# A change to a kernel

A Trainium2 kernel in raw Bass. Each change is traced through the code before it is run; then its result is given, and at the end why.

## The inputs

From the reference program:

~~~python
kernel_name = 'mk_conv_attn_hybrid_d4_conv_nchw256_r2_aa7cbd'
~~~

The reference program's inputs, by name, type and shape:

~~~text
x: float32 [4, 128, 32, 32]
L0_conv_gn_gamma: float32 [128]
L0_conv_gn_beta: float32 [128]
L0_conv_qkv_w: float32 [384, 128]
L0_conv_qkv_b: float32 [384]
L0_conv_proj_w: float32 [128, 128]
L0_conv_proj_b: float32 [128]
L1_conv_w_out: float32 [128, 128]
L1_conv_b_out: float32 [128]
L2_attn_w_qkv: float32 [128, 768]
L2_attn_w_out: float32 [256, 128]
L2_attn_b_out: float32 [128]
L2_ffn_Wr: float32 [128, 8]
L2_ffn_br: float32 [8]
L2_ffn_W1: float32 [8, 128, 128]
L2_ffn_b1: float32 [8, 128]
L2_ffn_g1: float32 [8, 128]
L2_ffn_be1: float32 [8, 128]
L2_ffn_m1: float32 [8, 128]
L2_ffn_v1: float32 [8, 128]
L2_ffn_W2: float32 [8, 128, 128]
L2_ffn_b2: float32 [8, 128]
L2_ffn_g2: float32 [8, 128]
L2_ffn_be2: float32 [8, 128]
L2_ffn_m2: float32 [8, 128]
L2_ffn_v2: float32 [8, 128]
L2_ffn_Wo: float32 [8, 128, 128]
L2_ffn_bo: float32 [8, 128]
L3_attn_g_in_w: float32 [384, 128]
L3_attn_g_in_b: float32 [384]
L3_attn_g_out_w: float32 [128, 128]
L3_attn_g_out_b: float32 [128]
L3_attn_t_in_w: float32 [384, 128]
L3_attn_t_in_b: float32 [384]
L3_attn_t_out_w: float32 [128, 128]
L3_attn_t_out_b: float32 [128]
L3_attn_fus_w1: float32 [256, 256]
L3_attn_fus_b1: float32 [256]
L3_attn_fus_w2: float32 [128, 256]
L3_attn_fus_b2: float32 [128]
L3_attn_ffn_w1: float32 [256, 128]
L3_attn_ffn_b1: float32 [256]
L3_attn_ffn_w2: float32 [128, 256]
L3_attn_ffn_b2: float32 [128]
L3_attn_gn_g: float32 [128]
L3_attn_gn_b: float32 [128]
L3_attn_fn_g: float32 [128]
L3_attn_fn_b: float32 [128]
L3_ffn_W_gat: float32 [128, 16]
L3_ffn_att_src: float32 [4, 4]
L3_ffn_att_dst: float32 [4, 4]
L3_ffn_b_gat: float32 [16]
L3_ffn_ln_gamma: float32 [16]
L3_ffn_ln_beta: float32 [16]
L3_ffn_W1: float32 [4, 128, 256]
L3_ffn_b1: float32 [4, 256]
L3_ffn_W2: float32 [4, 256, 128]
L3_ffn_b2: float32 [4, 128]
L3_ffn_edge_index: int32 [2, 524288]
~~~

## The kernel

This version passes the check below. Parts that the changes do not touch are left out, as marked.

~~~python
import itertools
from contextlib import ExitStack, contextmanager
import concourse.bass as bass
from concourse import mybir
F32 = mybir.dt.float32
BF16 = mybir.dt.bfloat16
I32 = mybir.dt.int32
ALU = mybir.AluOpType
ACT = mybir.ActivationFunctionType
AX = mybir.AxisListType
P = 128
B, IMG = 4, 32
N = IMG * IMG
NT = N // P
M = B * N
MT = M // P
BANK = 512
NC2 = N // BANK
ROW = 32
E1, E2 = 8, 4
# ... lines 21 to 24 left out
SERIAL = itertools.count()
# ... lines 26 to 29 left out
        sems = [c.enter_context(nc.semaphore(f"{n}_{next(SERIAL)}")) for n in names]
# ... lines 31 to 47 left out
        nc.all_engine_barrier(sem_only=True)
    nc.all_engine_barrier(sem_only=True)
def sbuf(nc, name, shape, dt):
    return nc.sbuf_tensor(f"{name}_{next(SERIAL)}", shape, dt)
def psum(nc, name, shape, dt):
    return nc.psum_tensor(f"{name}_{next(SERIAL)}", shape, dt)
# ... lines 54 to 61 left out
    def __init__(self, engine, sem):
        self.engine, self.sem, self.count = engine, sem, 0
    def add(self, instruction):
        instruction.then_inc(self.sem, 1)
        self.count += 1
# ... lines 67 to 72 left out
    def __init__(self, sem, each):
        self.sem, self.each = sem, each
    def wait(self, engine, b, count=None):
        engine.wait_ge(self.sem, b * self.each + (self.each if count is None else count))
class Bank:
    def __init__(self, psum, ready, off):
        self.psum, self.ready, self.off = psum, ready, off
# ... lines 80 to 92 left out
    def __init__(self, *programs):
        self.programs = [[start, start, program] for start, program in programs]
# ... lines 95 to 102 left out
def affine(nc, on_act, out, in_, scale=1.0, bias=0.0, func=ACT.Identity):
    if on_act:
        return nc.scalar.activation(out, in_, func, bias=bias, scale=scale)
    return nc.vector.tensor_scalar(out, in_, scale, bias, ALU.mult, ALU.add)
def product_pass(nc, ps, n, product, evacuate, by="ad"):
# ... lines 108 to 119 left out
        def _(act):
            for i in share["a"]:
                act.wait_ge(ready, i + 1)
                evacuate(True, i, ps[:, i % ring]).then_inc(by_act, 1)
        @block.vector
        def _(dve):
            for i in share["d"]:
                dve.wait_ge(ready, i + 1)
                evacuate(False, i, ps[:, i % ring]).then_inc(by_dve, 1)
def turn_tiles(nc, ps, ident, pairs, combine=None):
    def product(i, bank):
        for k, tile in enumerate(pairs[i][0]):
            last = nc.tensor.transpose(bank[0:tile.shape[1], k * P:(k + 1) * P], tile, ident[:])
        return last
# ... lines 134 to 144 left out
        link(nc.gpsimd.affine_select(out=out, in_=out, compare_op=compare, fill=fill, base=base,
                                     pattern=pattern, channel_multiplier=1))
# ... lines 147 to 155 left out
        link(nc.gpsimd.affine_select(out=view, in_=view, compare_op=ALU.is_ge, fill=0.0,
                                     base=size - 1, pattern=high, channel_multiplier=-1))
# ... lines 158 to 170 left out
        for part in range(3):
# ... lines 172 to 186 left out
C_G_IN = C_MOE + 80
C_G_OUT, C_T_IN, C_T_OUT, C_FUS1, C_FFN1, C_B1 = C_G_IN + 3, C_G_IN + 4, C_G_IN + 7, C_G_IN + 8, C_G_IN + 10, C_G_IN + 12
# ... lines 189 to 194 left out
        ps = c.enter_context(psum(nc, "ps_w", [P, 8, BANK], F32))
        rows = [(C_GN_G, w["L0_conv_gn_gamma"]), (C_GN_B, w["L0_conv_gn_beta"]), (C_QKV_B, w["L0_conv_qkv_b"]),
                (C_PROJ_B, w["L0_conv_proj_b"]), (C_L1_B, w["L1_conv_b_out"])]
# ... lines 198 to 233 left out
            def _(pool):
                nc.gpsimd.memset(table[:], 0.0).then_inc(cleared, 1)
                make_constants(nc, k, linker(pool, made))
            @block.sync
            def _(sp):
                for out, in_ in straight:
                    sp.dma_start(out, in_).then_inc(loaded, 16)
                sp.wait_ge(loaded, 16 * (len(straight) + len(sources) + n_row_loads))
# ... lines 242 to 260 left out
            def _(act):
                for j in range(2):
                    v = C_MOE + E1 * (4 + 5 * j)
                    nc.scalar.activation(k.bn[:, j, 0, :], k.cols[:, v:v + E1], ACT.Sqrt,
                                         bias=k.eps[:, 1:2]).then_inc(scaled, 1)
# ... lines 266 to 293 left out
        ps = c.enter_context(psum(nc, "gn_ps", [P, BANK], F32))
        block, chained, ready, averaged, rooted = c.enter_context(stage(nc, "chained", "moments", "averaged", "rooted"))
# ... lines 296 to 318 left out
        def _(pe):
            pe.wait_ge(ready, 1)
            nc.tensor.matmul(ps[:, 0:2], mean_matrix[:], s[:, 0:2], start=True, stop=True).then_inc(averaged, 1)
        @block.scalar
        def _(act):
            act.wait_ge(ready, 2)
            nc.scalar.activation(s[:, 6:7], s[:, 5:6], ACT.Sqrt, bias=k.eps[:, 0:1]).then_inc(rooted, 1)
def layer_norm(nc, k, x, out, gamma=None, beta=None, ps=None, turned=None):
    with ExitStack() as c:
        stats = c.enter_context(sbuf(nc, "ln_stats", [P, NT, 6], F32))
        s = c.enter_context(sbuf(nc, "ln_s", [P, NT, 2], F32))
        block, chained, collected, ready, rooted, normed, half_ready, turned_ready, off = c.enter_context(stage(
            nc, "chained", "collected", "variance", "rooted", "normed", "half_ready", "turned_ready", "off"))
        HALF = NT // 2
# ... lines 333 to 375 left out
STACK = 96
WIDTH = {16: 32, 32: 64}
VISIT = {16: 2, 32: 2}
# ... lines 379 to 412 left out
        def _(sp):
            for j in range(2):
                sp.wait_ge(split, j + 1)
                sp.dma_start(k.parts_dram[j].rearrange("s p n -> p s n"), parts[:, j]).then_inc(k.parted, 16)
# ... lines 417 to 419 left out
        for r, part in enumerate(blocks[j]):
# ... lines 421 to 427 left out
        def _(sp):
            start_stacks(sp, k, hd, 0)
        @block.scalar
        def _(act):
            start_stacks(act, k, hd, 1)
def dense_attention(nc, k, hd, o_cm, bias, w_out, finish, beside=None):
# ... lines 434 to 439 left out
    steps = [(g * share + j, m) for g in range(groups) for m in range(NT) for j in range(share)]
# ... lines 441 to 463 left out
    RING = 3
# ... lines 465 to 611 left out
            def carry_off(g):
                dve.wait_ge(mixed_ready, (ends[g] + 1) // visit)
                for n in range(NC2):
                    nc.vector.tensor_copy(rows_of_group(den, g, n),
                                          O[width * n + 32:width * (n + 1), :]).then_inc(off_by_dve, 1)
# ... lines 617 to 646 left out
            def _(pool):
                beside.split(pool, edges_loaded, edges_linked, edges_coded)
            @block.sync
            def _(sp):
                beside.load(sp, edges_loaded)
                beside.store(sp, edges_folded, edges_stored)
# ... lines 653 to 665 left out
    nc.all_engine_barrier(sem_only=True)
SPREAD = 5
def local_attention(nc, k, K, H, q, shifted_k, shifted_v, place, spread, w_out, out, mask=None, mirrored=False,
# ... lines 669 to 675 left out
    GR = SPREAD * H
    HALF = NT // 2
# ... lines 678 to 683 left out
        parts = c.enter_context(sbuf(nc, "loc_parts", [P, NT, groups, 3 * GR], BF16))
# ... lines 685 to 701 left out
            def half(x, u):
                return x[:, HALF * u:HALF * (u + 1)]
            def grouped(u):
                return half(att, u).rearrange("p t (g r) -> p (t g) r", r=GR)
            def part(i, u):
                return half(parts, u)[:, :, :, i * GR:(i + 1) * GR].rearrange("p t g r -> p (t g) r")
# ... lines 708 to 737 left out
                def _(pool):
                    nc.gpsimd.memset(padded[:], 0.0).then_inc(zeroed, 1)
# ... lines 740 to 860 left out
                def _(sp):
                    start_stacks(sp, k, next_stacks, 0)
                @block.scalar
                def _(act):
                    start_stacks(act, k, next_stacks, 1)
# ... lines 866 to 893 left out
def chunk(a, n, size=BANK):
    return a[:, n * size:(n + 1) * size]
def turn_image(nc, k, ps, x, out, combine=None):
    pairs = [([x[:, t, :] if len(x.shape) == 3 else chunk(x, t, P) for t in range(u, u + 4)],
              out[:, u:u + 4, :] if len(out.shape) == 3 else
              chunk(out, u // 4).rearrange("p (k n) -> p k n", n=P)) for u in range(0, NT, 4)]
    turn_tiles(nc, ps, k.ident, pairs, combine)
# ... lines 901 to 903 left out
        def _(act):
            for out, in_ in pairs[1::2]:
                nc.scalar.copy(out, in_).then_inc(by_act, 1)
        @block.vector
        def _(dve):
            for out, in_ in pairs[0::2]:
                nc.vector.tensor_copy(out, in_).then_inc(by_dve, 1)
# ... lines 911 to 923 left out
            def _(pool):
                nc.gpsimd.memset(k.stacks[STACK:STACK + 3, 1, 0:3], 1.0).then_inc(made, 1)
            @block.vector
            def _(dve):
                nc.vector.memset(k.stacks[STACK:STACK + 3, 1, 3:8], 1.0).then_inc(made, 1)
                nc.vector.memset(k.v_ext[:], 1.0).then_inc(made, 1)
# ... lines 930 to 935 left out
            def _(dve):
                nc.vector.memset(buffer[:], 0.0).then_inc(cleared, 1)
# ... lines 938 to 942 left out
        parts = c.enter_context(sbuf(nc, "l0_parts", [P, 2, 3, N], BF16))
# ... lines 944 to 957 left out
        ps = c.enter_context(psum(nc, "l0_ps", [P, 7, BANK], F32))
# ... lines 959 to 961 left out
def finish_attention(nc, k, b, x, edge_index):
    with ExitStack() as c:
        o_cm = c.enter_context(sbuf(nc, "l0_o", [P, N], F32))
        dense_attention(nc, k, 32, o_cm, k.cols[:, C_QKV_B + 2:C_QKV_B + 3], k.turned[:, 3, :],
# ... lines 966 to 968 left out
                        beside=EdgeSplit(nc, k, c, edge_index, b))
def local_attention_of_image(nc, k, b, x, pad):
    with ExitStack() as c:
        def sb(name, shape):
            return c.enter_context(sbuf(nc, name, shape, F32))
        group_norm(nc, k, x[:], pad[:, 2:2 + IMG, 2:2 + IMG], k.mean4, None, None)
        rows = BANK // IMG
# ... lines 976 to 978 left out
        def out(n, acc):
            return nc.vector.scalar_tensor_tensor(chunk(x, n), acc, k.cols[:, C_L1_B:C_L1_B + 1], chunk(x, n),
                                                  ALU.add, ALU.add)
# ... lines 982 to 987 left out
def linear_attention(nc, k, b):
    with ExitStack() as c:
        def sb(name, shape):
            return c.enter_context(sbuf(nc, name, shape, F32))
        G = 16
        t_tm, xn, xc = k.t_tm[:, b], sb("l2_xn", [P, NT, P]), sb("l2_xc", [P, N])
        kv, sq = sb("l2_kv", [P, NT, 4 * P]), sb("l2_sq", [P, NT, 4 * P])
        st = sb("l2_st", [P, NT, G])
        dots, mo, g = sb("l2_dots", [P, 2, P]), sb("l2_mo", [P, 2, P]), sb("l2_g", [P, P])
        ps = c.enter_context(psum(nc, "l2_ps", [P, 8, BANK], F32))
# ... lines 998 to 1054 left out
def mixture_weights(nc, k):
    with ExitStack() as c:
        feat = c.enter_context(sbuf(nc, "mw_feat", [P, N], F32))
        s = c.enter_context(sbuf(nc, "mw_s", [P, 2, NT], F32))
        ps = c.enter_context(psum(nc, "mw_ps", [P, 8, BANK], F32))
# ... lines 1060 to 1067 left out
        def product(i, bank):
# ... lines 1069 to 1075 left out
        with stage(nc, "chained", "exped") as (block, chained, exped):
            @block.vector
            def _(dve):
# ... lines 1079 to 1082 left out
                dve.wait_ge(exped, 1)
                link(nc.vector.tensor_reduce(s[:, 1], k.mix[:], AX.X, ALU.add))
                link(nc.vector.reciprocal(s[:, 1], s[:, 1]))
                link(nc.vector.tensor_tensor(k.mix[:], k.mix[:], s[:, 1].unsqueeze(2).broadcast_to([P, NT, E1]),
                                             ALU.mult))
            @block.scalar
            def _(act):
                act.wait_ge(chained, 2)
# ... lines 1091 to 1188 stand in the diff
    IN_GROUP = SHARE * NT
    STEPS = HEADS * NT
    VISIT, PROBS = 2, 4
    RING, HALVES = 2, 3
# ... lines 1193 to 1195 left out
    TURNS = 2 * STEPS
# ... lines 1197 to 1202 left out
    def __init__(self, nc, k, c):
        self.nc, self.k = nc, k
        def sb(name, shape, dt=F32):
            return c.enter_context(sbuf(nc, name, shape, dt))
# ... lines 1207 to 1217 left out
        self.parts, self.qk = sb("f_parts", [P, 3, N], BF16), sb("f_qk", [P, 2, N])
        self.lq, self.pads = sb("f_lq", [P, N]), sb("f_pads", [P, 2, N + 4])
        self.prod = sb("f_prod", [P, 2, N])
        self.rows, self.weighed = self.prod[0:self.ROWS, 0, :], self.prod[:].rearrange("p s (n q) -> p (s n) q", q=BANK)
# ... lines 1222 to 1224 left out
        self.hid, self.bent, self.straight = sb("f_hid", [P, 2, N]), sb("f_bent", [P, BANK]), sb("f_straight", [P, BANK])
        self.x2 = sb("f_x2", [P, NT, P])
# ... lines 1227 to 1261 left out
            def _(pe):
                nc.tensor.matmul(ps[:, 0:1], k.turned[:, k.t_g_out, :], k.cols[:, C_G_IN + 2:C_G_IN + 3], start=True,
                                 stop=True).then_inc(carried, 1)
        nc.all_engine_barrier(sem_only=True)
# ... lines 1266 to 1268 left out
        nc.all_engine_barrier(sem_only=True)
def fourth_layer_stream(nc, k, f, c):
    HD, HEADS, SHARE, GROUPS, IN_GROUP = f.HD, f.HEADS, f.SHARE, f.GROUPS, f.IN_GROUP
    STEPS, VISIT, PROBS, RING, HALVES, TURNS = f.STEPS, f.VISIT, f.PROBS, f.RING, f.HALVES, f.TURNS
    steps = [(b * HEADS + g * SHARE + j, m) for b in range(B) for g in range(GROUPS) for m in range(NT)
# ... lines 1274 to 1311 left out
    def semaphore(name):
        sem = c.enter_context(nc.semaphore(f"{name}_{next(SERIAL)}"))
        f.semaphores.append(sem.num)
        return sem
# ... lines 1316 to 1324 left out
    weighed, added = signal("weighed", 10), signal("added", 8)
# ... lines 1326 to 1330 left out
    dve_pre, dve_local, dve_tail, pool_pre, pool_tail = (
        semaphore(n) for n in ("dve_pre", "dve_local", "dve_tail", "pool_pre", "pool_tail"))
    x0 = Bank(side[:, 0], x0_ready, x0_off)
    x1 = Bank(side[:, 1], x1_ready, x1_off)
# ... lines 1335 to 1520 left out
        before, beside = starts(pre, local, tail)
# ... lines 1522 to 1656 left out
        def carry_off(group):
            act.wait_ge(mixed_ready, (last_step(group) + 1) // VISIT)
            if group >= 2:
                act.wait_ge(moved[group % 2], 16 * f.MOVES * (group // 2))
            nc.scalar.copy(f.raw[:, group % 2], O[:]).then_inc(o_off, 1)
        before, beside = starts(pre, local, tail)
# ... lines 1663 to 1684 left out
    def _(dve):
        link = linker(dve, parts_made)
# ... lines 1687 to 1709 left out
        def local(b):
            K, H = f.WINDOW, f.LOCAL_HEADS
# ... lines 1712 to 1791 left out
        before, beside = starts(pre, local, tail)
# ... lines 1793 to 1803 left out
    def _(pool):
# ... lines 1805 to 1844 left out
        def tail(b):
            xr, t_tm = f.xn[:, b % 3], k.t_tm[:, b]
# ... lines 1847 to 1873 left out
        before, beside = starts(pre, local, tail)
# ... lines 1875 to 1877 left out
    def _(sp):
        def pre(b):
            for j in range(2):
                yield 24 if j == 0 else 36
                split.wait(sp, b, j + 1)
                if b >= 2:
                    for loaded in stacked:
                        sp.wait_ge(loaded, 16 * f.LOADS * (b - 1))
                sp.dma_start(f.parts_dram[b % 2, j].rearrange("s p n -> p s n"), f.parts[:]).then_inc(parted.sem, 16)
# ... lines 1887 to 1889 left out
        def tail(b):
# ... lines 1891 to 1900 left out
            for h in range(HEADS):
                sp.dma_start(f.share_of[HD * h:HD * (h + 1), :],
                             f.inverse_dram[h].partition_broadcast(HD)).then_inc(share_in.sem, 16)
# ... lines 1904 to 1930 left out
        before, beside = starts(pre, local, tail)
# ... lines 1932 to 1934 left out
        for s in range(len(steps)):
# ... lines 1936 to 1940 left out
                    load_stacks(group + GROUPS)
            for n in range(NC2):
# ... lines 1943 to 1969 stand in the diff
BAND = MT // BANDS
SLOTS = 32
ALL = BANDS * SLOTS
FEAT = GH + GH * GE + GH
PIECE = EW // B
CLASSES = 8
# ... lines 1976 to 1981 left out
BY_CLASS, BY_OWNER = CLASSES * LIST, 16 * LIST
# ... lines 1983 to 2005 left out
class EdgeSplit:
    def __init__(self, nc, k, c, edge_index, i):
# ... lines 2008 to 2012 left out
        def sb(name, shape, dt=F32):
            return c.enter_context(sbuf(nc, name, shape, dt))
        self.raw = sb("es_raw", [P, 2, PIECE], I32)
        self.last, self.rest, self.t = sb("es_last", [P, PIECE]), sb("es_rest", [P, PIECE]), sb("es_t", [P, PIECE // 2])
        self.columns, self.candidates = sb("es_columns", [P, LAST_COLUMNS]), sb("es_candidates", [P, REST_COLUMNS])
        self.scratch, self.count = sb("es_scratch", [P, PIECE]), sb("es_count", [P, 2])
    def load(self, sp, loaded):
        for s in range(2):
            sp.dma_start(self.raw[:, s], self.ends[s]).then_inc(loaded, 16)
    def split(self, pool, loaded, linked, coded):
        nc, src, dst, last, rest = self.nc, self.raw[:, 0], self.raw[:, 1], self.last, self.rest
        link = linker(pool, linked)
        pool.wait_ge(loaded, 32)
# ... lines 2026 to 2033 left out
    def steps(self, dve, chained, coded, folded):
        nc, k = self.nc, self.k
        link = linker(dve, chained)
        dve.wait_ge(coded, 1)
        at = 0
# ... lines 2039 to 2042 left out
        at = 0
# ... lines 2044 to 2058 left out
    def store(self, sp, folded, stored):
# ... lines 2060 to 2070 left out
class FirstLists:
    def __init__(self, nc, k, c, r):
        self.nc, self.k, self.r = nc, k, r
        def sb(name, shape, dt=F32):
            return c.enter_context(sbuf(nc, name, shape, dt))
        self.columns, self.whole = sb("fl_columns", [P, B * LAST_COLUMNS]), sb("fl_whole", [P, 2, B * LAST_COLUMNS], I32)
        self.digits = sb("fl_digits", [P, 2, B * LAST_COLUMNS], BF16)
        self.x, self.list, self.scratch = sb("fl_x", [P, CANDIDATES]), sb("fl_list", [P, LIST]), sb("fl_s", [P, CANDIDATES])
    def load(self, sp, loaded):
        sp.dma_start(self.x[:], self.k.candidates_dram).then_inc(loaded, 16)
        sp.dma_start(self.columns[:], self.k.last_dram).then_inc(loaded, 16)
    def steps(self, dve, link, loaded, listed, left):
# ... lines 2083 to 2101 left out
    def store(self, sp, listed, left, stored):
# ... lines 2103 to 2112 left out
class ClassLists:
    def __init__(self, nc, k, c, r):
        self.nc, self.k = nc, k
        self.x, self.list, self.scratch = (c.enter_context(sbuf(nc, n, [P, w], F32)) for n, w in (
            ("cl_x", BY_CLASS), ("cl_list", LIST), ("cl_scratch", BY_CLASS)))
    def load(self, sp, loaded):
        for c in range(CLASSES):
            sp.dma_start(self.x[16 * c:16 * c + 16, :], spread_to_classes(self.k.lists[0], c)).then_inc(loaded, 16)
    def steps(self, dve, link, loaded, listed, left):
# ... lines 2122 to 2137 left out
    def store(self, sp, listed, left, stored):
        sp.wait_ge(listed, 1)
        sp.dma_start(self.k.lists[1], self.list[:]).then_inc(stored, 16)
        sp.wait_ge(left, 1)
        sp.dma_start(self.k.left_dram[:, LEFT_BY_CLASS:LEFT_BY_OWNER], self.x[:]).then_inc(stored, 16)
        sp.wait_ge(stored, 32)
OWNER_ROUNDS = 7
class OwnerLists:
    def __init__(self, nc, k, c, r):
        self.nc, self.k, self.r = nc, k, r
    def load(self, sp, loaded):
        for c in range(CLASSES):
            sp.dma_start(self.r.by_owner[16 * c:16 * c + 16, :], spread_to_owners(self.k.lists[1], c)).then_inc(loaded, 16)
    def steps(self, dve, link, loaded, listed, left):
        nc, k, x, found = self.nc, self.k, self.r.by_owner[:], self.r.found
# ... lines 2153 to 2160 left out
    def store(self, sp, listed, left, stored):
        pass
class OwnedSlots:
    def __init__(self, nc, k, c, r):
        self.nc, self.k, self.r = nc, k, r
        def sb(name, shape, dt=F32):
            return c.enter_context(sbuf(nc, name, shape, dt))
        self.scratch, self.banded = sb("os_scratch", [P, BY_OWNER]), sb("os_banded", [P, BANDS, LIST])
        self.code, self.f, self.whole = sb("os_code", [P, ALL]), sb("os_f", [P, 2, ALL]), sb("os_whole", [P, 2, ALL], I32)
    def load(self, sp, loaded):
        pass
    def steps(self, dve, link, loaded, listed, left):
        nc, k, x, found, banded = self.nc, self.k, self.r.by_owner[:], self.r.found, self.banded
# ... lines 2174 to 2180 left out
        nc.vector.tensor_copy(self.scratch[:, 0:1], found[:, 0:1]).then_inc(left, 1)
# ... lines 2182 to 2187 left out
        dve.wait_ge(left, 1)
        count_left(nc, k, link, banded[:].rearrange("p g n -> p (g n)"), self.scratch[:, 0:BANDS * LIST])
        nc.vector.tensor_copy(self.scratch[:, 0:1], found[:, 0:1]).then_inc(left, 1)
        yield
        dve.wait_ge(left, 2)
        decode(nc, k, link, self.code, self.f, self.whole, k.slot_from, k.slot_tile)
    def store(self, sp, listed, left, stored):
        sp.wait_ge(left, 1)
        sp.dma_start(self.k.left_dram[:, LEFT_BY_OWNER:LEFT_BANDED], self.r.by_owner[:]).then_inc(stored, 16)
        sp.wait_ge(left, 2)
        sp.dma_start(self.k.left_dram[:, LEFT_BANDED:LEFT], self.banded[:].rearrange("p g n -> p (g n)")).then_inc(stored, 16)
        sp.wait_ge(stored, 32)
# ... lines 2200 to 2213 left out
def count_laps(nc, k, link):
    rows, stored = k.laps[:, 0:1], k.laps[:, 1:2]
    link(nc.vector.tensor_scalar(k.laps[:, 2:3], rows, 1.0, 32.0, ALU.min, ALU.mult))
    link(nc.vector.tensor_scalar(k.laps[:, 3:4], rows, 4.0, 1.0, ALU.mult, ALU.add))
    link(nc.vector.tensor_tensor(rows, k.laps[:, 2:3], k.laps[:, 3:4], ALU.add))
    link(nc.vector.tensor_scalar(stored, stored, 1.0, float(WINDOWS - 1), ALU.min, ALU.mult))
    link(nc.vector.tensor_scalar(stored, stored, 1.0, None, ALU.add))
# ... lines 2221 to 2234 stand in the diff
        def _(pool):
            nc.gpsimd.iota(whole[:, 0:1], [[0, 1]], base=0, channel_multiplier=OWNED).then_inc(made, 1)
            nc.gpsimd.iota(k.tiles[:], [[1, MT]], base=1, channel_multiplier=0,
                           allow_small_or_imprecise_dtypes=True).then_inc(made, 1)
# ... lines 2239 to 2256 left out
    link(nc.vector.tensor_scalar(scratch, candidates, low, None, ALU.is_gt, ALU.add, accum_out=out))
# ... lines 2258 to 2262 left out
class Taking:
    def __init__(self, nc, k, e, c):
        self.nc, self.k, self.e = nc, k, e
        def sb(name, shape, dt=F32):
            return c.enter_context(sbuf(nc, name, shape, dt))
# ... lines 2268 to 2284 left out
    def exponents(self, act, g, shifted, exped):
        act.wait_ge(shifted, g + 1)
        self.nc.scalar.activation(self.n[:, 1], self.n[:, 1], ACT.Exp).then_inc(exped, 1)
        self.nc.scalar.activation(self.p[:], self.z[:], ACT.Exp).then_inc(exped, 1)
    def band(self, dve, link, g, packed, shifted, exped, banded):
# ... lines 2290 to 2297 left out
        best, change, total, part, own = (n[:, i] for i in range(5))
# ... lines 2299 to 2333 left out
class Refill:
    def __init__(self, nc, k, c, window):
        self.nc, self.k = nc, k
        def sb(name, shape, dt=F32):
            return c.enter_context(sbuf(nc, name, shape, dt))
# ... lines 2339 to 2344 left out
    def load(self, sp, loaded):
        for here, there in self.places:
            sp.dma_start(here, there).then_inc(loaded, 16)
    def store(self, sp, drawn, stored, spread):
# ... lines 2349 to 2379 left out
def take_in_slots(nc, k, e, window):
    with ExitStack() as c:
        def sb(name, shape, dt=F32):
            return c.enter_context(sbuf(nc, name, shape, dt))
# ... lines 2384 to 2388 left out
        rows, last_row = sb("ts_rows", [P, MT, FEAT]), sb("ts_last", [P, FEAT])
        n = sb("ts_n", [P, 3, GH, MT])
        ps = c.enter_context(psum(nc, "ts_ps", [P, 2, BANK], F32))
# ... lines 2392 to 2405 left out
        def _(pool):
            t.gather(pool, gathered)
# ... lines 2408 to 2485 left out
def choose_experts(nc, k, e):
    with ExitStack() as c:
        def sb(name, shape):
            return c.enter_context(sbuf(nc, name, shape, F32))
# ... lines 2490 to 2499 stand in the diff
            link(nc.vector.tensor_tensor(both[:, 2], k.shift[:], e.shift[:], ALU.max))
            link(nc.vector.tensor_tensor(both[:, 0], k.shift[:], both[:, 2], ALU.subtract))
            nc.vector.tensor_tensor(both[:, 1], e.shift[:], both[:, 2], ALU.subtract).then_inc(final, 1)
            dve.wait_ge(exped, 1)
            for den, num, part in ((k.den, k.num, both[:, 0]), (e.den, e.num, both[:, 1])):
# ... lines 2505 to 2521 left out
            nc.vector.tensor_reduce(st[:, 1], sq[:], AX.X, ALU.add).then_inc(final, 1)
            dve.wait_ge(rooted, 1)
# ... lines 2524 to 2539 left out
            nc.vector.tensor_tensor(s[:], s[:], st[:, 3].unsqueeze(1).broadcast_to([P, GE, MT]), ALU.subtract).then_inc(final, 1)
            dve.wait_ge(exped, 2)
# ... lines 2542 to 2544 left out
            nc.vector.tensor_tensor(s[:], s[:], st[:, 4].unsqueeze(1).broadcast_to([P, GE, MT]), ALU.mult).then_inc(chosen, 1)
        @block.sync
        def _(sp):
# ... lines 2548 to 2562 stand in the diff
            nc.scalar.activation(both[:, 0:2], both[:, 0:2], ACT.Exp).then_inc(exped, 1)
            act.wait_ge(final, 2)
# ... lines 2565 to 2572 stand in the diff
    with stage(nc) as (block,):
        @block.sync
        def _(sp):
            sp.dma_start(k.x1[:], w["L3_ffn_W1"].rearrange("e d h -> d e h")).then_inc(k.late, 16)
            sp.dma_start(k.x2[:], w["L3_ffn_W2"].rearrange("e (s h) d -> h e s d", h=P)).then_inc(k.late, 16)
            sp.dma_start(k.x2_b[:], w["L3_ffn_b2"]).then_inc(k.late, 16)
    e = Edges()
    e.shift, e.den, e.a_dst = (sb(f"own_{n}", [P, GH, MT]) for n in ("shift", "den", "a_dst"))
    e.num = sb("own_num", [P, GE, GH, MT])
    laps = nc.values_load(k.laps_int[0:1, 0:1], min_val=0, max_val=8 * EDGES)
    windows = nc.values_load(k.laps_int[0:1, 1:2], min_val=0, max_val=WINDOWS)
    nc.all_engine_barrier(sem_only=True)
# ... lines 2585 to 2601 stand in the diff
    with ExitStack() as c:
        def sb(name, shape, dt=F32):
            return c.enter_context(sbuf(nc, name, shape, dt))
        k = Kept()
        k.xn_cm = sb("xn_cm", [P, B, N])
        k.x_cm = k.xn_cm
        k.t_tm = sb("t_tm", [P, B, NT, P])
        k.left, k.bounds, k.band_low, k.tiles = (sb(n, [P, w]) for n, w in (
            ("left", 3), ("bounds", 4), ("band_low", BANDS + 1), ("tiles", MT)))
# ... lines 2611 to 2614 left out
        k.ident, k.place32 = sb("ident", [P, P]), sb("place32", [P, 9 * 4])
# ... lines 2616 to 2620 left out
        k.cols, k.qb, k.bn = sb("cols", [P, P]), sb("qb", [P, 8]), sb("bn", [P, 2, 2, E1])
        k.ident_b = sb("ident_b", [P, P], BF16)
# ... lines 2623 to 2628 stand in the diff
        k.rows, k.wide = sb("rows", [1, 2, P]), sb("wide", [P, 6, P])
        k.last_dram = nc.dram_tensor("last_columns", [P, B * LAST_COLUMNS], F32).ap()
        k.candidates_dram = nc.dram_tensor("candidates", [P, CANDIDATES], F32).ap()
        k.left_dram = nc.dram_tensor("left_codes", [P, LEFT], F32).ap()
        k.digits_dram = nc.dram_tensor("last_digits", [P, 2, B * LAST_COLUMNS], BF16).ap()
# ... lines 2634 to 2639 stand in the diff
                return c2.enter_context(sbuf(nc, name, shape, F32))
            k.mean16, k.mean4, k.block32 = (sb2(n, [P, P]) for n in ("mean16", "mean4", "block32"))
            k.place16 = sb2("place16", [P, 25 * 8])
            k.spread16 = c2.enter_context(sbuf(nc, "spread16", [120, SPREAD * P], BF16))
            k.w_kv, k.w_o2 = sb2("w_kv", [P, 4 * P]), sb2("w_o2", [P, 2, P])
            k.m1, k.m2, k.mo = (sb2(n, [P, E1, P]) for n in ("m1", "m2", "mo"))
            k.mo_b, k.wr, k.mix, k.mix_t = sb2("mo_b", [E1, P]), sb2("wr", [P, E1]), sb2("mix", [P, NT, E1]), sb2("mix_t", [E1, N])
            load_weights(nc, k, w)
            make_bounds(nc, k)
            first_layers(nc, k, w["L3_ffn_edge_index"])
# ... lines 2650 to 2662 stand in the diff
L1_conv_b_out L2_attn_w_qkv L2_attn_w_out L2_attn_b_out L2_ffn_Wr L2_ffn_br L2_ffn_W1 L2_ffn_b1 L2_ffn_g1 L2_ffn_be1
L2_ffn_m1 L2_ffn_v1 L2_ffn_W2 L2_ffn_b2 L2_ffn_g2 L2_ffn_be2 L2_ffn_m2 L2_ffn_v2 L2_ffn_Wo L2_ffn_bo L3_attn_g_in_w
# ... lines 2665 to 2679 left out
~~~

## The check

Each version is built for the chip and then run in the instruction-level simulator with its race detector on. The run must end, and the outputs must be finite and agree with the reference within bounds. A version can fail by a data race, a semaphore race, a deadlock, NaN or inf, wrong values, a read of memory that it has not written, or a refusal by the build. The simulator fills memory that was never written with NaN and refuses most reads of bytes that still belong to an earlier tile.

## Change 1, to the kernel above

~~~diff
--- before.py
+++ after.py
@@ -1091,98 +1091,104 @@
                 nc.scalar.activation(k.mix[:], k.mix[:], ACT.Exp).then_inc(exped, 1)
         turn_tiles(nc, ps, k.ident, [([k.mix[:, t] for t in range(u, u + 4)],
                                       k.mix_t[:, u * P:(u + 4) * P].rearrange("p (k n) -> p k n", n=P)) for u in (0, 4)])
-def mixture(nc, k, xc, t_tm, weight, weight_t, experts, bias, hidden, out_parts, beside=None):
+def batch_normed_mixtures(nc, k):
     with ExitStack() as c:
-        ps = c.enter_context(psum(nc, "mx_ps", [P, 8, BANK], F32))
-        def bias_product(i, bank):
-            for t in range(4):
-                last = nc.tensor.matmul(bank[:, t * P:(t + 1) * P], chunk(weight_t, 4 * i + t, P), bias, start=True,
-                                        stop=True)
-            return last
-        product_pass(nc, ps, 2, bias_product, lambda on_act, i, bank: nc.vector.tensor_tensor(
-            t_tm[:, 4 * i:4 * i + 4].rearrange("p t n -> p (t n)"), bank,
-            t_tm[:, 4 * i:4 * i + 4].rearrange("p t n -> p (t n)"), ALU.add), by="d")
-        n_h = hidden.n
-        block, hidden_ready, hidden_off, out_ready, added, loaded, chained, listed, left, stored = c.enter_context(
-            stage(nc, "hidden_ready", "hidden_off", "out_ready", "added", "loaded", "chained", "listed", "left", "stored"))
-        RING = 6
+        def sb(name, shape, dt=F32):
+            return c.enter_context(sbuf(nc, name, shape, dt))
+        r = Routing()
+        r.by_owner, r.found = sb("by_owner", [P, BY_OWNER]), sb("found", [P, LIST])
+        parts = [part(nc, k, c, r) for part in (FirstLists, ClassLists, OwnerLists, OwnedSlots)]
+        mix, h1, h2 = sb("bm_mix", [P, E1, N]), sb("bm_h1", [P, N]), sb("bm_h2", [P, 2, N])
+        ps = c.enter_context(psum(nc, "bm_ps", [P, 8, BANK], F32))
+        (block, hidden_ready, hidden_off, weighed, out_ready, added, mix_out, mix_in, chained, *of_parts) = c.enter_context(
+            stage(nc, "hidden_ready", "hidden_off", "weighed", "out_ready", "added", "mix_out", "mix_in", "chained",
+                  *(f"{n}_{i}" for i in range(len(parts)) for n in ("loaded", "listed", "left", "stored"))))
+        of_part = [of_parts[4 * i:4 * i + 4] for i in range(len(parts))]
+        HIDDEN, runs = 4, B * E1
+        def out_bank(b, u):
+            return ps[:, HIDDEN + 2 * (b % 2) + u]
+        def half(x, u):
+            return chunk(h2[:, x % 2], u)
         @block.tensor
         def _(pe):
-            for e in range(experts + 1):
-                if e < experts:
-                    for i in range(n_h):
-                        g = e * n_h + i
-                        if g >= RING:
-                            pe.wait_ge(hidden_off, g - RING + 1)
-                        need = hidden.needs(i)
-                        if need is not None:
-                            pe.wait_ge(hidden_off, e * n_h + need + 1)
-                        hidden.product(e, i, ps[:, g % RING]).then_inc(hidden_ready, 1)
-                if e >= 1:
-                    for u in range(2):
-                        o = 2 * (e - 1) + u
-                        pe.wait_ge(hidden_off, e * n_h)
-                        if o >= 2:
-                            pe.wait_ge(added, 4 * (o - 1))
-                        for t in range(4):
-                            parts = out_parts(e - 1, 4 * u + t)
-                            for j, (lhs, rhs) in enumerate(parts):
-                                last = nc.tensor.matmul(ps[:, 6 + u, t * P:(t + 1) * P], lhs, rhs, start=(j == 0),
-                                                        stop=(j == len(parts) - 1))
-                        last.then_inc(out_ready, 1)
+            def hidden(x, i):
+                b, e = divmod(x, E1)
+                g = 4 * x + i
+                if g >= HIDDEN:
+                    pe.wait_ge(hidden_off, g - HIDDEN + 1)
+                if i < 2:
+                    w1, inner = k.m1[:, e], chunk(k.xn_cm[:, b], i)
+                else:
+                    pe.wait_ge(hidden_off, 4 * x + i - 1)
+                    w1, inner = k.m2[:, e], chunk(h1, i - 2)
+                nc.tensor.matmul(ps[:, g % HIDDEN], w1, inner, start=True, stop=True).then_inc(hidden_ready, 1)
+            def out(x, u):
+                b, e = divmod(x, E1)
+                bank = out_bank(b, u)
+                if e == 0:
+                    if b >= 2:
+                        pe.wait_ge(added, 2 * (b - 2) + u + 1)
+                    for t in range(4):
+                        nc.tensor.matmul(bank[:, t * P:(t + 1) * P], chunk(k.mix_t, 4 * u + t, P), k.mo_b[:], start=True,
+                                         stop=False)
+                pe.wait_ge(weighed, 2 * x + u + 1)
+                for t in range(4):
+                    last = nc.tensor.matmul(bank[:, t * P:(t + 1) * P], chunk(half(x, u), t, P), k.mo[:, e], start=False,
+                                            stop=(e == E1 - 1))
+                if e == E1 - 1:
+                    last.then_inc(out_ready, 1)
+            for x in range(runs + 1):
+                for u in range(2):
+                    if x < runs:
+                        hidden(x, 2 * u)
+                        hidden(x, 2 * u + 1)
+                    if x >= 1:
+                        out(x - 1, u)
         @block.scalar
         def _(act):
-            for e in range(experts):
-                for i in range(n_h):
-                    g = e * n_h + i
-                    if i == 0 and e >= 2:
-                        act.wait_ge(out_ready, 2 * (e - 1))
-                    act.wait_ge(hidden_ready, g + 1)
-                    hidden.evacuate(e, i, ps[:, g % RING]).then_inc(hidden_off, 1)
-        if beside is not None:
-            @block.sync
-            def _(sp):
-                beside.load(sp, loaded)
-                beside.store(sp, listed, left, stored)
+            for x in range(runs):
+                e = x % E1
+                for i in range(4):
+                    j, n = divmod(i, 2)
+                    act.wait_ge(hidden_ready, 4 * x + i + 1)
+                    nc.scalar.activation(chunk(h1, n) if j == 0 else half(x, n), ps[:, (4 * x + i) % HIDDEN], ACT.Relu,
+                                         bias=k.bn[:, j, 1, e:e + 1], scale=k.bn[:, j, 0, e:e + 1]).then_inc(hidden_off, 1)
+        @block.sync
+        def _(sp):
+            sp.dma_start(k.mix_dram, k.mix_t[:]).then_inc(mix_out, 16)
+            parts[0].load(sp, of_part[0][0])
+            sp.wait_ge(mix_out, 16)
+            for e in range(E1):
+                sp.dma_start(mix[:, e], k.mix_dram[e].partition_broadcast(P)).then_inc(mix_in, 16)
+            for i, (part, (loaded, listed, left, stored)) in enumerate(zip(parts, of_part)):
+                if i >= 1:
+                    part.load(sp, loaded)
+                part.store(sp, listed, left, stored)
         @block.vector
         def _(dve):
-            if beside is not None:
-                beside_steps = beside.steps(dve, linker(dve, chained), loaded, listed, left)
-            for e in range(experts):
+            link = linker(dve, chained)
+            def lists():
+                for part, (loaded, listed, left, stored) in zip(parts, of_part):
+                    yield from part.steps(dve, link, loaded, listed, left)
+            def add(b, u):
+                rows = k.t_tm[:, b, 4 * u:4 * u + 4].rearrange("p t n -> p (t n)")
+                dve.wait_ge(out_ready, 2 * b + u + 1)
+                nc.vector.tensor_tensor(rows, out_bank(b, u), rows, ALU.add).then_inc(added, 1)
+            steps = lists()
+            for x in range(runs):
+                b, e = divmod(x, E1)
                 for u in range(2):
-                    if beside is not None:
-                        next(beside_steps, None)
-                    dve.wait_ge(out_ready, 2 * e + u + 1)
-                    for t in range(4):
-                        tt = 4 * u + t
-                        if e >= 1:
-                            dve.wait_ge(added, 8 * (e - 1) + tt + 1)
-                        nc.vector.scalar_tensor_tensor(t_tm[:, tt], ps[:, 6 + u, t * P:(t + 1) * P],
-                                                       weight[:, tt, e:e + 1], t_tm[:, tt], ALU.mult,
-                                                       ALU.add).then_inc(added, 1)
-            if beside is not None:
-                for _ in beside_steps:
-                    pass
-class Hidden:
-    def __init__(self, n, needs, product, evacuate):
-        self.n, self.needs, self.product, self.evacuate = n, needs, product, evacuate
-def batch_normed_mixture(nc, k, b, beside):
-    with ExitStack() as c:
-        t_tm, xc = k.t_tm[:, b], k.xn_cm[:, b]
-        h1 = c.enter_context(sbuf(nc, "bm_h1", [P, N], F32))
-        h2 = c.enter_context(sbuf(nc, "bm_h2", [P, 2, N], F32))
-        def product(e, i, bank):
-            if i < 2:
-                return nc.tensor.matmul(bank, k.m1[:, e], chunk(xc, i), start=True, stop=True)
-            return nc.tensor.matmul(bank, k.m2[:, e], chunk(h1, i % 2), start=True, stop=True)
-        def evacuate(e, i, bank):
-            out = chunk(h1, i) if i < 2 else h2[:, e % 2, (i % 2) * BANK:(i % 2 + 1) * BANK]
-            j = i // 2
-            return nc.scalar.activation(out, bank, ACT.Relu, bias=k.bn[:, j, 1, e:e + 1], scale=k.bn[:, j, 0, e:e + 1])
-        hidden = Hidden(4, lambda i: None if i < 2 else i - 2, product, evacuate)
-        mixture(nc, k, xc, t_tm, k.mix, k.mix_t, E1, k.mo_b[:], hidden,
-                lambda e, t: [(h2[:, e % 2, t * P:(t + 1) * P], k.mo[:, e])],
-                beside=beside)
+                    if b == 0:
+                        dve.wait_ge(mix_in, 16 * (e + 1))
+                    dve.wait_ge(hidden_off, 4 * x + 2 + u + 1)
+                    nc.vector.tensor_tensor(half(x, u), half(x, u), chunk(mix[:, e], u), ALU.mult).then_inc(weighed, 1)
+                    next(steps, None)
+                    if b >= 1 and e == 1:
+                        add(b - 1, u)
+            for _ in steps:
+                pass
+            for u in range(2):
+                add(B - 1, u)
 ROOT_MAGIC = float(0x5f3759df)
 class Fourth:
     HD, HEADS, SHARE, GROUPS = 16, 8, 2, 4
@@ -1943,27 +1949,85 @@
                 beside.turn(NC2 * s + n)
         move(all_groups - 1)
         beside.finish()
-def gelu_mixture(nc, k, b, out):
+def gelu_mixtures(nc, k, out):
     with ExitStack() as c:
-        t_tm, xc, gates, gates_t = k.t_tm[:, b], k.xn_cm[:, b], k.gates[:, b], k.gates_t[:, b]
         hid = c.enter_context(sbuf(nc, "gm_h", [P, 2, 2, N], F32))
-        def product(e, i, bank):
-            half, n = divmod(i, 2)
-            return nc.tensor.matmul(bank, k.x1[:, e, half * P:(half + 1) * P], chunk(xc, n), start=True, stop=True)
-        def evacuate(e, i, bank):
-            half, n = divmod(i, 2)
-            return nc.scalar.activation(chunk(hid[:, e % 2, half], n), bank, ACT.Gelu,
-                                        bias=k.cols[:, C_B1 + 2 * e + half:C_B1 + 2 * e + half + 1])
-        hidden = Hidden(4, lambda i: None, product, evacuate)
-        mixture(nc, k, xc, t_tm, gates, gates_t, E2, k.x2_b[:], hidden,
-                lambda e, t: [(hid[:, e % 2, s, t * P:(t + 1) * P], k.x2[:, e, s]) for s in range(2)])
-        with ExitStack() as c2:
-            ps = c2.enter_context(psum(nc, "gm_ps2", [P, 8, BANK], F32))
-            turn_image(nc, k, ps, t_tm, xc)
-        with stage(nc) as (block,):
-            @block.sync
-            def _(sp):
-                sp.dma_start(out[b].rearrange("c h w -> c (h w)"), xc).then_inc(k.stored, 16)
+        ps = c.enter_context(psum(nc, "gm_ps", [P, 8, BANK], F32))
+        block, hidden_ready, hidden_off, weighed, out_ready, out_off = c.enter_context(stage(
+            nc, "hidden_ready", "hidden_off", "weighed", "out_ready", "out_off"))
+        HIDDEN, runs = 4, B * E2
+        def out_bank(b, n):
+            return ps[:, HIDDEN + 2 * (b % 2) + n]
+        def columns(x, n):
+            return hid[:, x % 2, :, n * BANK:(n + 1) * BANK]
+        @block.tensor
+        def _(pe):
+            def hidden(x, n):
+                b, e = divmod(x, E2)
+                for half in range(2):
+                    g = 4 * x + 2 * n + half
+                    if g >= HIDDEN:
+                        pe.wait_ge(hidden_off, g - HIDDEN + 1)
+                    nc.tensor.matmul(ps[:, g % HIDDEN], k.x1[:, e, half * P:(half + 1) * P], chunk(k.xn_cm[:, b], n),
+                                     start=True, stop=True).then_inc(hidden_ready, 1)
+            def product(x, n):
+                b, e = divmod(x, E2)
+                bank = out_bank(b, n)
+                if e == 0:
+                    if b >= 2:
+                        pe.wait_ge(out_off, 2 * (b - 2) + n + 1)
+                    for t in range(4):
+                        nc.tensor.matmul(bank[:, t * P:(t + 1) * P], k.t_tm[:, b, 4 * n + t, :], k.ident[:], start=True,
+                                         stop=False)
+                    nc.tensor.matmul(bank, k.x2_b[:], chunk(k.gates_t[:, b], n), start=False, stop=False)
+                pe.wait_ge(weighed, 2 * x + n + 1)
+                for half in range(2):
+                    last = nc.tensor.matmul(bank, k.x2[:, e, half], columns(x, n)[:, half], start=False,
+                                            stop=(e == E2 - 1 and half == 1))
+                if e == E2 - 1:
+                    last.then_inc(out_ready, 1)
+            pe.wait_ge(k.late, 48)
+            pe.wait_ge(k.gates_in, 16)
+            for x in range(runs + 1):
+                for n in range(2):
+                    if x < runs:
+                        hidden(x, n)
+                    if x >= 1:
+                        product(x - 1, n)
+        @block.scalar
+        def _(act):
+            for x in range(runs):
+                e = x % E2
+                for n in range(2):
+                    for half in range(2):
+                        g = 4 * x + 2 * n + half
+                        act.wait_ge(hidden_ready, g + 1)
+                        at = C_B1 + 2 * e + half
+                        nc.scalar.activation(columns(x, n)[:, half], ps[:, g % HIDDEN], ACT.Gelu,
+                                             bias=k.cols[:, at:at + 1]).then_inc(hidden_off, 1)
+        @block.vector
+        def _(dve):
+            def carry_off(b, n):
+                dve.wait_ge(out_ready, 2 * b + n + 1)
+                nc.vector.tensor_copy(chunk(k.xn_cm[:, b], n), out_bank(b, n)).then_inc(out_off, 1)
+            for x in range(runs):
+                b, e = divmod(x, E2)
+                for n in range(2):
+                    dve.wait_ge(k.gates_in, 16 * (x + 2))
+                    dve.wait_ge(hidden_off, 4 * x + 2 * (n + 1))
+                    gate = chunk(k.gates_wide[:, b, e], n).unsqueeze(1).broadcast_to([P, 2, BANK])
+                    nc.vector.tensor_tensor(columns(x, n), columns(x, n), gate, ALU.mult).then_inc(weighed, 1)
+                    if b >= 1 and e == 1:
+                        carry_off(b - 1, n)
+            for n in range(2):
+                carry_off(B - 1, n)
+        @block.sync
+        def _(sp):
+            for b in range(B):
+                image = out[b].rearrange("c h w -> c (h w)")
+                for n in range(2):
+                    sp.wait_ge(out_off, 2 * b + n + 1)
+                    sp.dma_start(chunk(image, n), chunk(k.xn_cm[:, b], n)).then_inc(k.stored, 16)
 ROUNDS = 12
 LIST = 8 * ROUNDS
 BANDS = 4
@@ -2221,14 +2285,6 @@
     link(nc.vector.tensor_copy(k.laps_int[:], k.laps[:, 0:2]))
 class Routing:
     pass
-def experts_and_edges(nc, k):
-    with ExitStack() as c:
-        r = Routing()
-        r.by_owner, r.found = (c.enter_context(sbuf(nc, n, [P, w], F32)) for n, w in (
-            ("by_owner", BY_OWNER), ("found", LIST)))
-        for b, part in enumerate((FirstLists, ClassLists, OwnerLists, OwnedSlots)):
-            with ExitStack() as c2:
-                batch_normed_mixture(nc, k, b, part(nc, k, c2, r))
 def make_bounds(nc, k):
     with sbuf(nc, "bounds_int", [P, 2], I32) as whole, stage(nc, "made", "chained") as (block, made, chained):
         @block.gpsimd
@@ -2490,10 +2546,8 @@
         agg, sq = sb("ch_agg", [P, MT, GH * GE]), sb("ch_sq", [P, MT, GH * GE])
         st, both = sb("ch_st", [P, 6, MT]), sb("ch_both", [P, 3, GH, MT])
         s, rank = sb("ch_s", [P, GE, MT]), sb("ch_rank", [P, GE, MT])
-        ps = c.enter_context(psum(nc, "ch_ps", [P, BANK], F32))
-        block, chained, rooted, exped, final, chosen, stored, loaded, gates_ready, gates_off = c.enter_context(stage(
-            nc, "chained", "rooted", "exped", "final", "chosen", "stored", "loaded", "gates_ready",
-            "gates_off"))
+        block, chained, rooted, exped, final, chosen, stored = c.enter_context(stage(
+            nc, "chained", "rooted", "exped", "final", "chosen", "stored"))
         @block.vector
         def _(dve):
             link = linker(dve, chained)
@@ -2548,15 +2602,11 @@
             sp.wait_ge(chosen, 1)
             sp.dma_start(k.gates_dram.rearrange("v (p t) -> p v t", t=MT), s[:]).then_inc(stored, 16)
             sp.wait_ge(stored, 16)
-            sp.dma_start(k.gates_t[:].rearrange("v b n -> v (b n)"), k.gates_dram).then_inc(loaded, 16)
-        @block.tensor
-        def _(pe):
-            pe.wait_ge(loaded, 16)
+            sp.dma_start(k.gates_t[:].rearrange("v b n -> v (b n)"), k.gates_dram).then_inc(k.gates_in, 16)
             for b in range(B):
-                for t in range(NT):
-                    at = (b * NT + t) * E2
-                    last = nc.tensor.transpose(ps[:, at:at + E2], k.gates_t[:, b, t * P:(t + 1) * P], k.ident[0:E2, 0:E2])
-            last.then_inc(gates_ready, 1)
+                for v in range(E2):
+                    sp.dma_start(k.gates_wide[:, b, v], k.gates_dram[v, b * N:(b + 1) * N].partition_broadcast(
+                        P)).then_inc(k.gates_in, 16)
         @block.scalar
         def _(act):
             act.wait_ge(final, 1)
@@ -2565,8 +2615,6 @@
             nc.scalar.activation(st[:, 1], st[:, 1], ACT.Sqrt, bias=k.eps[:, 0:1], scale=1.0 / 16).then_inc(rooted, 1)
             act.wait_ge(final, 3)
             nc.scalar.activation(s[:], s[:], ACT.Exp).then_inc(exped, 1)
-            act.wait_ge(gates_ready, 1)
-            nc.scalar.copy(k.gates[:].rearrange("p b t v -> p (b t v)"), ps[:, 0:MT * E2]).then_inc(gates_off, 1)
 class Edges:
     pass
 def route(nc, k, w, sb):
@@ -2585,17 +2633,13 @@
     with loop(nc, 0, windows) as window:
         with loop(nc, 0, laps):
             take_in_slots(nc, k, e, window)
-    k.gates_t, k.gates = sb("gates_t", [E2, B, N]), sb("gates", [P, B, NT, E2])
+    k.gates_t, k.gates_wide = sb("gates_t", [E2, B, N]), sb("gates_wide", [P, B, E2, N])
     choose_experts(nc, k, e)
-    with stage(nc) as (block,):
-        @block.tensor
-        def _(pe):
-            pe.wait_ge(k.late, 48)
 def wait_for_output(nc, k):
     with stage(nc) as (block,):
         @block.sync
         def _(sp):
-            sp.wait_ge(k.stored, 16 * B)
+            sp.wait_ge(k.stored, 32 * B)
 class Kept:
     pass
 def build(nc, w, out):
@@ -2623,6 +2667,7 @@
         k.parts_dram = nc.dram_tensor("parts_dram", [2, 3, P, N], BF16).ap()
         k.stored = c.enter_context(nc.semaphore("stored"))
         k.late = c.enter_context(nc.semaphore("late"))
+        k.gates_in = c.enter_context(nc.semaphore("gates_in"))
         k.parted = c.enter_context(nc.semaphore("parted"))
         k.stacked = [c.enter_context(nc.semaphore(f"stacked_{g}")) for g in range(2)]
         k.w_gat, k.gat = sb("w_gat", [P, FEAT]), sb("gat", [P, 5, GH * GE])
@@ -2634,6 +2679,7 @@
         k.lists = [nc.dram_tensor(f"lists_{i}", [P, LIST], F32).ap() for i in range(2)]
         k.drawn_dram = nc.dram_tensor("drawn", [P, 8], F32).ap()
         k.features = nc.dram_tensor("features", [M, FEAT], F32).ap()
+        k.mix_dram = nc.dram_tensor("mix", [E1, N], F32).ap()
         k.gates_dram = nc.dram_tensor("gates", [E2, M], F32).ap()
         with ExitStack() as c2:
             def sb2(name, shape):
@@ -2650,13 +2696,11 @@
             with loop(nc, 0, B) as b:
                 linear_attention(nc, k, b)
             mixture_weights(nc, k)
-            experts_and_edges(nc, k)
+            batch_normed_mixtures(nc, k)
         fourth_layer(nc, k)
         k.x1, k.x2, k.x2_b = sb("x1", [P, E2, 2 * P]), sb("x2", [P, E2, 2, P]), sb("x2_b", [E2, P])
         route(nc, k, w, sb)
-        for b in range(B):
-            gelu_mixture(nc, k, b, out)
-            nc.all_engine_barrier(sem_only=True)
+        gelu_mixtures(nc, k, out)
         wait_for_output(nc, k)
         LAST_STAGE.close()
 NAMES = """x L0_conv_gn_gamma L0_conv_gn_beta L0_conv_qkv_w L0_conv_qkv_b L0_conv_proj_w L0_conv_proj_b L1_conv_w_out
~~~

### Trace

1. Hunks in order.
- `mixture`, `Hidden` and `batch_normed_mixture` go. `batch_normed_mixtures` arrives with `bm_mix` [P,E1,N], `bm_h1`, `bm_h2`, PSUM `bm_ps` (8 banks), 25 stage semaphores and all four list parts in one stage.
- `gelu_mixture` becomes `gelu_mixtures`, with `gm_h`, `gm_ps`, three output-side semaphores, outputs in channel-major form in banks 4 to 7, and two output DMAs per image.
- `experts_and_edges` goes.
- `choose_experts` loses its PSUM tile, transposes and copy. It gains 16 broadcast DMAs into `k.gates_wide` on `k.gates_in`.
- `route` swaps `gates` for `gates_wide` [P,B,E2,N] and loses its wait on `k.late`.
- `wait_for_output` waits `32 * B`. `build` adds `gates_in`, `mix_dram` and the new calls.

2. Space. `gates_wide` is 4·4·1024·4 = 64 KiB a partition and `gm_h` 16 KiB. With `xn_cm` 16, `t_tm` 16, `gates_t` 16 and `x1` plus `x2` 8, that makes 136 KiB before the smaller tensors. `bm_mix` is 32 KiB. Several allocations are left out, so no total can be formed. The printed part gives no refusal.

3. Hidden banks in the first mixture. PE at x=0 writes g=0, 1, then i=2 waits `hidden_off` ≥ 1 and reads `chunk(h1, 0)`, and i=3 waits ≥ 2. At x=1, g=4 waits ≥ 1, so bank 0 was drained. In the last run, x=31, g=124 waits ≥ 121. Does ACT overwrite `h1` too soon? Its i=0 write at x+1 waits `hidden_ready` ≥ 4x+5, and PE matmuls complete in program order, so i=2 of run x has read `h1`. That closes.

4. `h2`. ACT writes `half(x, 0)` after `hidden_ready` ≥ 4x+3. PE issued `out(x-2, ...)` in iteration x-1, before `hidden(x, 2)`, so the old slot has been read. `out` in turn waited `weighed`, so DVE's in-place write to that slot is over as well. DVE waits `hidden_off` ≥ 4x+3+u, which is the matching activation. PE waits `weighed` ≥ 2x+u+1. All three engines are ordered.

5. Output banks and deadlock. Images 0 and 1 use banks 4,5 and 6,7. At b=2, e=0 PE waits `added` ≥ u+1, and DVE adds image 0 at x=9, long before it needs run 16. The last adds come after `out_ready` 7 and 8. No cycle appears. DVE touches banks 4 to 7 and ACT banks 0 to 3, and the handshakes keep PE off a bank being read.

6. Written bits in those banks. For e=0 PE runs four matmuls at `bank[:, t * P:(t + 1) * P]` with `start=True, stop=False`, and only afterwards four with `start=False`. What is left of the bits after the four? The PSUM page of the Trainium skill says that a first matmul clears the bits of the whole 2 KiB bank on the quadrants written, while leaving the data. t=0 sets columns 0–127. t=1 clears them and sets 128–255. t=2 leaves only 256–383, and t=3 leaves only 384–511. The expert product for t=0 then finds clear bits at 0–127 and overwrites the `mix_t` by `mo_b` term. t=1 and t=2 do likewise, and only t=3 adds. Experts 1 to 7 accumulate correctly afterwards. The bias of three quarters of the tokens is lost. The old form finished each column group before starting the next, so its clears harmed nothing.

7. The same question for the last mixture. At e=0 the four matmuls `k.t_tm[:, b, 4 * n + t, :]` by `k.ident` use `start=True` on 128-column pieces. Bits survive only on 384–511. The next matmul, `k.x2_b` by `chunk(k.gates_t[:, b], n)`, covers all 512 columns with `start=False`. It overwrites 0–383 with the gated bias alone and adds only on 384–511. The later expert products add to that. So 384 of every 512 output columns lose the residual `t_tm`, for all images and both halves. `carry_off` copies this to `xn_cm`, which goes to `out`. The residual is the main stream of the network, so the error is large and finite.

8. DMA semaphores. `mix_in` gets eight DMAs in flight, and DVE waits `16 * (e + 1)`. `gates_in` gets 17, with waits 16 and `16 * (x + 2)`, the last 272 = 16·17. The counts match. Do partial counts identify a DMA? The DMA page of the Trainium skill warns that a later DMA's engine increments can fill the count of an earlier one. So early thresholds such as `mix_in` ≥ 16 are unsound on silicon. For `gates_in`, a stage ends in between, but nothing printed waits for these DMAs, so they may still be flying. Whether the detector separates increments of one queue is not shown. This remains a possible semaphore race.

9. List parts in one stage. SP loads part 0, then the mix rows, then stores part i and loads part i+1. `ClassLists.store` waits `stored` ≥ 32. DVE takes up to 64 steps and then drains the rest, and SP waits only for `listed`, `left` and `stored`. No cycle is visible. The hand-over on DVE from `OwnerLists` to `OwnedSlots`, formerly split by a stage end, rests on left-out lines.

10. Remaining operands in the last mixture. `x2_b` [4,128] with `gates_t` [4,512] gives [128,512], one bank, legal. DVE reads `columns` and a broadcast gate, both in SBUF. PE's `pe.wait_ge(k.late, 48)` replaces the removed wait. `carry_off(b-1, n)` overwrites `xn_cm` of an image whose hidden products PE issued before that `out_ready`. The output DMAs follow `out_off`, and 8 × 16 = 128 = `32 * B`.

11. Weighing. On a chip the lost bits in steps 6 and 7 occur on every schedule and reach `out`. The partial DMA waits of step 8 come earlier in the program but are only possible, since they depend on how increments of one queue are treated. The forecast is a run that ends with finite outputs that miss the reference, because the repeated `start=True` pieces in one bank drop the residual from three quarters of the columns.

Verdict before the run: it gives wrong values (chance of passing: 17 in 100).

### Result

The version failed with a semaphore race.

~~~text
SemaphoreRace: DVE (I-5873) waits for semaphore $137 mix_in_364 >= 16, which can be met by SP (I-5829) (incremented it to 16) and also by SP (I-5831) (incremented it to 48): on hardware the wait may pass after either.
~~~

## Trying a fix

Step 8 found it: I-5829's increment to 16 and I-5831's to 48 both meet DVE I-5873's wait `mix_in` >= 16. The waits must count every DMA, those on `gates_in` too. Steps 6 and 7 hold; a first matmul over all 512 columns mends both.

~~~diff
--- before.py
+++ after.py
@@ -1129,6 +1129,8 @@
                     if b >= 2:
                         pe.wait_ge(added, 2 * (b - 2) + u + 1)
+                    nc.tensor.matmul(bank, k.ident[:], k.t_tm[:, b, 4 * u:4 * u + 4].rearrange("p t n -> p (t n)"),
+                                     start=True, stop=False)
                     for t in range(4):
-                        nc.tensor.matmul(bank[:, t * P:(t + 1) * P], chunk(k.mix_t, 4 * u + t, P), k.mo_b[:], start=True,
+                        nc.tensor.matmul(bank[:, t * P:(t + 1) * P], chunk(k.mix_t, 4 * u + t, P), k.mo_b[:], start=False,
                                          stop=False)
                 pe.wait_ge(weighed, 2 * x + u + 1)
@@ -1174,5 +1176,5 @@
                 rows = k.t_tm[:, b, 4 * u:4 * u + 4].rearrange("p t n -> p (t n)")
                 dve.wait_ge(out_ready, 2 * b + u + 1)
-                nc.vector.tensor_tensor(rows, out_bank(b, u), rows, ALU.add).then_inc(added, 1)
+                nc.vector.tensor_copy(rows, out_bank(b, u)).then_inc(added, 1)
             steps = lists()
             for x in range(runs):
@@ -1180,5 +1182,5 @@
                 for u in range(2):
                     if b == 0:
-                        dve.wait_ge(mix_in, 16 * (e + 1))
+                        dve.wait_ge(mix_in, 16 * E1)
                     dve.wait_ge(hidden_off, 4 * x + 2 + u + 1)
                     nc.vector.tensor_tensor(half(x, u), half(x, u), chunk(mix[:, e], u), ALU.mult).then_inc(weighed, 1)
@@ -1977,8 +1979,8 @@
                     if b >= 2:
                         pe.wait_ge(out_off, 2 * (b - 2) + n + 1)
+                    nc.tensor.matmul(bank, k.x2_b[:], chunk(k.gates_t[:, b], n), start=True, stop=False)
                     for t in range(4):
-                        nc.tensor.matmul(bank[:, t * P:(t + 1) * P], k.t_tm[:, b, 4 * n + t, :], k.ident[:], start=True,
+                        nc.tensor.matmul(bank[:, t * P:(t + 1) * P], k.t_tm[:, b, 4 * n + t, :], k.ident[:], start=False,
                                          stop=False)
-                    nc.tensor.matmul(bank, k.x2_b[:], chunk(k.gates_t[:, b], n), start=False, stop=False)
                 pe.wait_ge(weighed, 2 * x + n + 1)
                 for half in range(2):
@@ -1988,5 +1990,5 @@
                     last.then_inc(out_ready, 1)
             pe.wait_ge(k.late, 48)
-            pe.wait_ge(k.gates_in, 16)
+            pe.wait_ge(k.gates_in, 16 * (B * E2 + 1))
             for x in range(runs + 1):
                 for n in range(2):
@@ -2014,5 +2016,5 @@
                 b, e = divmod(x, E2)
                 for n in range(2):
-                    dve.wait_ge(k.gates_in, 16 * (x + 2))
+                    dve.wait_ge(k.gates_in, 16 * (B * E2 + 1))
                     dve.wait_ge(hidden_off, 4 * x + 2 * (n + 1))
                     gate = chunk(k.gates_wide[:, b, e], n).unsqueeze(1).broadcast_to([P, 2, BANK])
~~~

`mix_in` is now awaited at 128, all eight DMAs, and `gates_in` at 272, all 17, so no partial count can satisfy a wait. One 512-column matmul opens each output bank; the residual enters the first mixture through `k.ident`, so DVE only copies. No allocation grows. The risk left is the hand-over from `OwnerLists` to `OwnedSlots` without a stage end, which rests on left-out lines. A pass is likely. Chance of passing: 76 in 100.

The patched version stopped with an error in the simulator.

~~~text
RuntimeError: I-5055: start=False matmul into bm_ps_357 outside an open accumulation group in that PSUM bank (none started, already stopped, or the data belongs to another group): missing start=True?
~~~

### A second try, on top of the first

The run shows the `mix_in` message gone; the first patch fell short elsewhere. I-5055 is a `start=False` matmul into `bm_ps_357` with no open group. Expert products end with `stop=(e == E1 - 1)` on each of four pieces. The first patch opens one group over the whole bank; at e=7, t=0 carries `stop=True` and closes it, so t=1 to 3 come after the stop. A count of PE's instructions back from the race's SP numbers puts I-5055 near `out(7, 0)`, likely t=1, some 150 after the first bias pieces, so those were accepted. The stop must stand on the bank's last matmul alone, e=7 with t=3, which also carries `out_ready`. `gelu_mixtures` already does so with `half == 1`.

~~~diff
--- before.py
+++ after.py
@@ -1137,5 +1137,5 @@
                 for t in range(4):
                     last = nc.tensor.matmul(bank[:, t * P:(t + 1) * P], chunk(half(x, u), t, P), k.mo[:, e], start=False,
-                                            stop=(e == E1 - 1))
+                                            stop=(e == E1 - 1 and t == 3))
                 if e == E1 - 1:
                     last.then_inc(out_ready, 1)
~~~

Each output bank of the first mixture now has one start, on the residual matmul over 512 columns, and one stop, on the last piece of the last expert. The matmuls between fall inside that group. In the last mixture the bias product starts and the final full-bank product stops. No wait or size changes. What remains is the unprinted list hand-over and anything this error hid in later stages, so a pass is likely but not sure. Chance of passing: 80 in 100.

The patched version passed the check.

The passing run confirms that the whole-sum waits remove the race and that one start and one stop per output bank are accepted; it was not run on a chip. Waiting for all eight broadcasts, and all 17 DMAs on `gates_in`, is more order than needed: it gives up starting on the first row while later ones fly. No run tested the `gates_in` waits or the new matmul order in `gelu_mixtures` alone.

## Why change 1 failed

A running total names no transfer, because DMAs in flight together need not complete in issue order; only the last threshold, 128 = 8·16, needs all eight. The Trainium skill's DMA page gives the rule: completion is not FIFO per issuing engine. Among DMAs on one semaphore, an increment left out of a wait's count is safe only when ordered after the wait or after the counted increments. Before the change no such DMA existed: DVE took the weights from `weight[:, tt, e:e + 1]`, already in SBUF, and the gates came from PE transposes after one DMA on `loaded`.

The second run adds the simulator's rule for groups: a `stop=True` on one piece that covers all 128 partitions closes the group of the whole bank, so a later `start=False` piece is refused. On trn2 the PSUM page says that `last_mm` has no observable effect, so that refusal guards no chip fault.

A chip could give wrong values with the failing version. The DMA page records stale partitions under such a wait, and DVE could multiply `half(x, u)` by parts of `mix[:, 0]` not yet landed.

The trace in hindsight. Step 8 reached the fault and quoted the right rule, but stopped at "Whether the detector separates increments of one queue is not shown". Step 11 then ranked it "only possible". The check lists a semaphore race as a failure, and waits below the full sum of eight DMAs in flight together on `mix_in` fit that by construction, whatever values come out, so it precedes a comparison of outputs. Step 11's forecast of a run that ends with finite outputs that miss the reference was therefore false.

The wrong values of steps 6 and 7 follow from the PSUM page. The failing version was stopped before any comparison, so that effect was not run. In the patched version one matmul over all 512 columns carries the only `start=True` of each output bank.

The trace looked only at the starts. It did not question `stop=(e == E1 - 1)` on each of four pieces, which the second run's message bears on.

Step 1 counts 25 stage semaphores. The printed names give 8 + 4·4 = 24. Step 9 says that SP waits only for `listed`, `left` and `stored`; SP also has `sp.wait_ge(mix_out, 16)`, which its own first DMA meets, so no cycle follows from it.

To carry over. When a change issues several DMAs on one semaphore with no wait between them, check every threshold below the full sum: a wait there is a semaphore race, even on one issuing queue, unless the increments it leaves out are ordered after the wait or after those it counts. Under this check such a race should be ranked ahead of wrong values.
